# A change to a kernel

A Trainium2 kernel in raw Bass. Each change is traced through the code before it is run; then its result is given, and at the end why.

## The inputs

From the reference program:

~~~python
kernel_name = 'mk_vit_tower_d1_tok_img512_r4_0ab9c4'
~~~

The reference program's inputs, by name, type and shape:

~~~text
x: float32 [128, 3, 224, 224]
L0_tok_W: float32 [128, 2352]
L0_tok_b: float32 [128]
L0_tok_class_token: float32 [1, 128]
L0_tok_pos_embed: float32 [65, 128]
L0_attn_W_c: float32 [256, 128]
L0_ffn_ln_in_g: float32 [128]
L0_ffn_ln_in_b: float32 [128]
L0_ffn_router_w: float32 [128, 16]
L0_ffn_router_b: float32 [16]
L0_ffn_ew1: float32 [16, 128, 512]
L0_ffn_eb1: float32 [16, 512]
L0_ffn_ew2: float32 [16, 512, 128]
L0_ffn_eb2: float32 [16, 128]
L0_ffn_sw1: float32 [128, 256]
L0_ffn_sb1: float32 [256]
L0_ffn_sw2: float32 [256, 128]
L0_ffn_sb2: float32 [128]
L0_ffn_ff_ln_g: float32 [128]
L0_ffn_ff_ln_b: float32 [128]
L0_ffn_ff_w1: float32 [128, 512]
L0_ffn_ff_b1: float32 [512]
L0_ffn_ff_w2: float32 [512, 128]
L0_ffn_ff_b2: float32 [128]
~~~

## The kernel

This version passes the check below. Parts that the changes do not touch are left out, as marked.

~~~python
from contextlib import ExitStack
import numpy as np
import concourse.bass as bass
from concourse import mybir
F32 = mybir.dt.float32
F32R = mybir.dt.float32r
BF16 = mybir.dt.bfloat16
U32 = mybir.dt.uint32
I32 = mybir.dt.int32
ALU = mybir.AluOpType
ACT = mybir.ActivationFunctionType
AX = mybir.AxisListType
P = 128
D = 128
BATCH, CH, IMG, PATCH = 128, 3, 224, 28
NP = IMG // PATCH
SEQ = NP * NP
KROWS = CH * PATCH
PATCH_TILES = BATCH * SEQ // P
TILES = PATCH_TILES + 1
GT = 4
GTOK = GT * P
GIMG = GTOK // SEQ
GROUPS = PATCH_TILES // GT
TOKENS = TILES * P
E, DH, DS = 16, 512, 256
EC, SC = DH // P, DS // P
TOPK = 2
# ... lines 29 to 31 left out
EROWS = 256
EH = EROWS // P
CAP = -(-TOKENS // EROWS) * EROWS + EROWS
EXPERT_TILES = (TOKENS * TOPK + E * (EROWS - 1)) // EROWS
SPARE_TILES = EXPERT_TILES - TOKENS * TOPK // EROWS
ZROWS = E * CAP + SPARE_TILES * EROWS
MAIN = 21
BLOCKS = ((0, 32), (32, 64), (64, KROWS))
EXTRA = PATCH - MAIN
W_TILES = -(-MAIN // 4)
FOURTH = 96
# ... lines 43 to 46 left out
UNITS = QUADS + 1
HALVES = 2
# ... lines 49 to 55 stand in the diff
V_FB1 = V_SB2 + 1
V_FB2 = V_FB1 + EC
V_LG, V_LB, V_FG, V_FB, V_TB = V_FB2 + 1, V_FB2 + 2, V_FB2 + 3, V_FB2 + 4, V_FB2 + 5
V_END = V_TB + 1
def constants():
    c = np.zeros((P, C_END), np.float32)
    c[:, C_ID:C_ID + P] = np.eye(P)
    row = np.arange(P) % SEQ
    c[:, C_MASK:C_MASK + SEQ] = np.arange(SEQ)[None] < row[:, None]
    c[:, C_MASK + SEQ - 1] = 1
    c[:, C_CLS] = row == SEQ - 1
    c[:, C_KEEP] = row != SEQ - 1
    c[:, C_IOTA:C_IOTA + E] = np.arange(E)
# ... lines 69 to 74 stand in the diff
    with ExitStack() as ctx:
        def sb(name, shape, dt=F32):
            return ctx.enter_context(nc.sbuf_tensor(name, shape, dt))
        def sem(name):
# ... lines 79 to 86 stand in the diff
        ident = cst[:, C_ID:C_ID + P]
        mask = cst[:, C_MASK:C_MASK + SEQ]
        iota = cst[:, C_IOTA:C_IOTA + E]
        pref = sb("pref", [P, P], BF16)
        ones = sb("ones", [P, P], BF16)
# ... lines 92 to 95 left out
        pos_t = sb("pos_t", [P, D])
        wp = sb("wp", [P, MAIN, D])
        wc = sb("wc", [P, 2, D])
        rw = sb("rw", [P, E])
# ... lines 100 to 106 stand in the diff
        XZ = XCOLS // 4
        region = sb("region", [P, 2 * XCOLS])
# ... lines 109 to 113 left out
        def carve(n):
            carved[0] += n
            assert carved[0] <= 2 * XCOLS
            return region[:, carved[0] - n:carved[0]]
# ... lines 118 to 124 stand in the diff
        sw1_t = carve(DS)
        sw2_t = carve(SC * D).rearrange("p (c d) -> p c d", c=SC)
        fw1_t = carve(DH)
        fw2_t = carve(EC * D).rearrange("p (c d) -> p c d", c=EC)
        gat = [carve(GT * TOPK * D).rearrange("p (t k d) -> p t k d", t=GT, k=TOPK) for _ in range(2)]
        shs = carve(SC * GTOK).rearrange("p (c r) -> p c r", c=SC)
        shF = carve(GTOK)
        moe = carve(GT * D).rearrange("p (t d) -> p t d", t=GT)
# ... lines 133 to 146 left out
        h4h, h4l, hth, htl = (parts[:, i * GTOK:(i + 1) * GTOK] for i in range(4))
        fw1h, fw1l = (wparts[:, i * DH:(i + 1) * DH] for i in range(2))
        sw1h, sw1l = (wparts[:, 2 * DH + i * DS:2 * DH + (i + 1) * DS] for i in range(2))
        def tm(name):
            return sb(name, [P, GT, D])
# ... lines 152 to 167 stand in the diff
        vecs = rr[0:V_END, 3]
        st = sb("st", [P, GT, 6])
        mv = sb("mv", [P, GT, 2])
# ... lines 171 to 173 left out
        rstd2 = sb("rstd2", [P, 2 * GT])
# ... lines 175 to 185 left out
        i8 = sb("i8", [P, GT, 8], U32)
        i2 = sb("i2", [P, GT * TOPK])
        d18 = sb("d18", [P, GT, E + TOPK])
        oh = sb("oh", [P, GT * TOPK, E])
        m2 = sb("m2", [P, GT, E], BF16)
# ... lines 191 to 202 stand in the diff
        ejt = sb("ejt", [P, 2])
        tj = sb("tj", [P, 1])
# ... lines 205 to 211 stand in the diff
            return bank[b][:, 0:GT * w].rearrange("p (t d) -> p t d", t=GT)
        pa = bank[0]
        t1, t2, s_ps, t3 = tiles_of(2), bank[3], tiles_of(1), bank[5]
        c_ps, w_ps, t4, t5 = bank[2], bank[3], tiles_of(4), bank[5]
        l_ps = bank[6][:, 0:GT * E].rearrange("p (t e) -> p t e", t=GT)
        p_ps = bank[7][:, 0:(GT + 1) * E].rearrange("p (t e) -> p t e", t=GT + 1)
        w_laid, pads_zeroed = sem("w_laid"), sem("pads_zeroed")
        ld_id, ld_const, ld_w = sem("ld_id"), sem("ld_const"), sem("ld_w")
# ... lines 220 to 233 left out
        r_ready, t5_done, hT_ready, l_done = sem("r_ready"), sem("t5_done"), sem("hT_ready"), sem("l_done")
        rs_ready = sem("rs_ready")
        gate_ready, gexp_ready, m2_ready, p_done, pos_ready = (
            sem("gate_ready"), sem("gexp_ready"), sem("m2_ready"), sem("p_done"), sem("pos_ready"))
        dve_step = sem("dve_step")
# ... lines 239 to 246 stand in the diff
        tin_done, h2T_ready, up_done, eh_ready = sem("tin_done"), sem("h2T_ready"), sem("up_done"), sem("eh_ready")
        w1h_ready, w1l_ready, h2h_ready, h2l_ready = sem("w1h_ready"), sem("w1l_ready"), sem("h2h_ready"), sem("h2l_ready")
        down_done, eb2_loaded, yout_ready = sem("down_done"), sem("eb2_loaded"), sem("yout_ready")
# ... lines 250 to 257 stand in the diff
        shd_done, shF_ready, tsh_done, mix_done = sem("shd_done"), sem("shF_ready"), sem("tsh_done"), sem("mix_done")
# ... lines 259 to 267 left out
        def bc(ap, shape):
            return ap.to_broadcast(shape)
        def groups(eng, first, last, body):
            assert (last - first) % 2 == 0
            with eng.Fori(0, (last - first) // 2) as i:
                for j in range(first, first + 2):
                    body(i * 2 + j, j % 2, i + j // 2)
        def one(body, g):
            body(g, g % 2, g // 2)
        def plain(eng):
            eng.sem_inc(wait_carried, 1)
# ... lines 279 to 282 left out
        def block_parts(k, u, n):
            lo, hi = BLOCKS[n]
# ... lines 285 to 287 left out
        def zero_gap(eng, g, b, done):
            w = XCOLS // GIMG
            eng.memset(xb[g][2 * 32:FOURTH, b * w:(b + 1) * w], 0.0).then_inc(done, 1)
        def units_before(g, u):
            return g * (HALVES * UNITS) + u * UNITS
        def zero_tails(eng, first):
            eng.wait_ge(tail_ready, 1)
            with eng.Fori(0, E // 8) as e:
# ... lines 296 to 302 stand in the diff
        def _(sp):
            def load_x(g, k, u):
                for b in range(u * HIMG, (u + 1) * HIMG):
                    if isinstance(g, int) and g < 2:
# ... lines 307 to 309 left out
                    dst = xb[k][0:KROWS].rearrange("p (b n w) -> p b n w", b=GIMG, n=NP)[:, b]
                    for c in range(CH):
                        src = x[bass.ds(g * GIMG + b, 1), c].rearrange("o (n y) w -> y (o n) w", y=PATCH)
                        sp.dma_start(dst[c:KROWS:CH], src).then_inc(x_loaded[k][u], 16)
# ... lines 314 to 316 left out
            def stores(r, k, h, nt=GT):
# ... lines 318 to 322 left out
                sp.dma_start(r_dram[:, bass.ds(tile, nt)], rr[:, 0:nt]).then_inc(r_free, 16)
            sp.dma_start(cst[:, :], consts).then_inc(ld_id, 16)
# ... lines 325 to 328 left out
            load_x(1, 1, 1)
# ... lines 330 to 336 stand in the diff
                reload_x(g + 2, k, 1)
# ... lines 338 to 340 left out
            groups(sp, 2, GROUPS - 2, step)
# ... lines 342 to 346 left out
            def expert_weights(j, n):
                ex = sp.value_load(ejc[0:1, bass.ds(j, 1)], min_val=0, max_val=E - 1)
                sp.wait_ge(w1l_ready, j - 3) if n >= 4 else None
                sp.dma_start(w1b[n % 4], ew1[bass.ds(ex, 1)].rearrange("o d h -> d (o h)")).then_inc(w1_loaded[n % 4], 16)
                sp.wait_ge(down_done, j - 3) if n >= 4 else None
                sp.dma_start(w2b[n % 4], ew2[bass.ds(ex, 1)].rearrange("o (c p) d -> p (o c) d", p=P))\
                  .then_inc(w2_loaded[n % 4], 16)
            def first_row(j):
# ... lines 355 to 362 stand in the diff
                expert_weights(j, n)
# ... lines 364 to 368 left out
            sp.wait_ge(z_free[0], 16 + 16 * TOPK + 16 * TOPK * GT * GROUPS // 2)
            sp.wait_ge(z_free[1], 16 + 16 * TOPK * GT * GROUPS // 2)
            sp.wait_ge(spare_zeroed, 16 * (SPARE_TILES - 2))
# ... lines 372 to 378 left out
            for dst, src in ((sw1_t, sw1), (sw2_t, sw2.rearrange("(c p) d -> p c d", p=P)), (fw1_t, fw1),
                             (fw2_t, fw2.rearrange("(c p) d -> p c d", p=P))):
                sp.dma_start(dst, src).then_inc(w3_loaded, 16)
            for q in range(2):
                sp.dma_start(ht3[q], ht_dram[:, q * GT:(q + 1) * GT].rearrange("p t c -> p (t c)")).then_inc(ht_loaded[q], 16)
            with sp.Fori(1, 1 + GROUPS) as i:
                for n in range(4):
                    expert_loads(i * 4 + n, 4 + n)
                sp.dma_start(r_res[:, bass.ds(i * GTOK - GTOK, GTOK)].rearrange("p (t d) -> p t d", t=GT),
                             r_dram[:, bass.ds(i * GT - GT, GT)]).then_inc(r_loaded, 16)
            sp.dma_start(r_res[:, PATCH_TILES * D:], r_dram[:, PATCH_TILES]).then_inc(r_loaded, 16)
# ... lines 390 to 392 left out
            def load_ht(q, k, n, nt=GT):
                sp.wait_ge(u_done, n)
                sp.dma_start(ht3[k][:, 0:nt * P].rearrange("p (t c) -> p t c", t=nt),
                             ht_dram[:, bass.ds(q * GT, nt)]).then_inc(ht_loaded[k], 16)
            def store_out(q, nt=GT):
                sp.wait_ge(out_ready, q + 2)
                res = r_res.rearrange("p (t d) -> p t d", d=D)
                for t in range(nt):
                    if nt == GT:
                        dst = out[bass.ds(q * GIMG + 2 * t, 2), 1:SEQ + 1]
                    else:
# ... lines 404 to 418 stand in the diff
            sp.wait_ge(out_stored, 16 * TILES)
        @block.scalar
        def _(act):
# ... lines 422 to 432 left out
            for dst, src in loads:
                act.dma_start(dst, src).then_inc(ld_const, 16)
# ... lines 435 to 444 left out
            act.activation(cols[:, :], bank[7][:, 0:V_END], ACT.Copy).then_inc(cols_ready, 1)
            act.wait_ge(setup_t, 2)
            act.activation(xclsT, bank[7][:, P:2 * P], ACT.Copy).then_inc(xclsT_ready, 1)
            act.activation(xs[:, :, SEQ - 1], bank[7][:, P:P + GIMG], ACT.Copy)
            act.wait_ge(cols_ready, 1)
            def copy_units(g, k, lo, hi):
                for n in range(lo, hi):
# ... lines 452 to 457 left out
                    src = half(k, u)
# ... lines 459 to 472 left out
            def take_z(g, k, h, nt=GT):
                if not (isinstance(g, int) and g == 0):
                    act.wait_ge(hT_free, g * 16)
                act.wait_ge(t5_done, g + 1)
                act.activation(hT[:, 0:nt * P], t5[:, 0:nt * P], ACT.Identity, scale=col(V_LG), bias=col(V_LB))\
                   .then_inc(hT_ready, 1)
# ... lines 479 to 488 left out
            def route_b(g, nt=GT):
                act.wait_ge(gate_ready, g + 1)
                act.activation(d18[:, 0:nt], d18[:, 0:nt], ACT.Exp, scale=1.0 / TEMP).then_inc(gexp_ready, 1)
# ... lines 492 to 497 left out
            def take_w(g, nt=GT):
                act.wait_ge(w_done, g + 1)
                act.activation(th[:, 0:nt * P], w_ps[:, 0:nt * P], ACT.Tanh, scale=0.5).then_inc(th_ready, 1)
            def body(g, k, h, ahead=2, nt=GT):
# ... lines 502 to 511 left out
                high(7, 9)
# ... lines 513 to 520 stand in the diff
                    take_patch(g + 1)
# ... lines 522 to 538 left out
            def take_in(j, n):
                act.wait_ge(h2l_ready, j - 1) if n > 1 else None
                act.wait_ge(tin_done, j + 1)
# ... lines 542 to 565 left out
            def silu3(n, b, dst, bias, w):
                act.wait_ge(u_done, n + 1)
                act.activation(dst[:, 0:w], bank[b][:, 0:w], ACT.Silu, bias=bias).then_inc(u_used, 1)
# ... lines 569 to 583 left out
            def ff_out(q, nt=GT):
                act.wait_ge(ffd_done, q + 1)
                act.activation(oF[:, 0:nt * P], bank[4][:, 0:nt * P], ACT.Identity, bias=col(V_FB2)).then_inc(oF_ready, 1)
# ... lines 587 to 589 left out
            act.wait_ge(sb2q_ready, 1)
# ... lines 591 to 596 left out
            def step3(q, k, h, sh3=GT, sh2=GT, z1=GT, now=GT, n=None):
                n = q * 6 + 6 if n is None else n
                if sh3:
                    ht_high(q + 3, 1 - k, h + (k + 3) // 2, sh3)
                ff_silu(q, n, now)
                if sh2:
                    sh_out(q + 2, sh2)
                if z1:
                    z_in(q + 1, z1)
                ff_out(q, now)
                if sh3:
                    sh_silu(q + 3, n + 4, sh3)
# ... lines 609 to 616 left out
        def _(pool):
# ... lines 618 to 624 left out
            def rstd(var_ready, n, dst, var, ready):
                pool.wait_ge(var_ready, n)
                pool.tensor_tensor(dst, var, neghalf[:, 0:var.shape[1]], ALU.pow).then_inc(ready, 1)
# ... lines 628 to 634 stand in the diff
                pool.wait_ge(pos_ready, r + 1)
                plain(pool)
                for t in range(nt):
                    for s in range(TOPK):
                        n = t * TOPK + s
                        pool.indirect_dma_start(z_rows, bass.IndirectOffsetOnAxis(posg[k][:, n:n + 1], 0),
                                                z[k][:, t], None).then_inc(z_free[k], 16)
# ... lines 642 to 650 left out
            groups(pool, 2, GROUPS, step)
# ... lines 652 to 704 stand in the diff
                if n == 0:
                    dve.wait_ge(x_loaded[k][u], h * (16 * HIMG * CH) + 16 * HIMG * CH)
                dst, src = block_parts(k, u, n)
                dve.tensor_copy(dst, src).then_inc(block_moved, 1)
            for n in range(3):
                zero_gap(dve, *DVE_GAPS[n], gap_zeroed_dve)
# ... lines 711 to 721 stand in the diff
            for j, (lo, hi) in enumerate(BLOCKS):
                for c in range(CH):
                    first = lo + (c - lo) % CH
                    rows = len(range(first, hi, CH))
                    y = (first - c) // CH
                    at = FOURTH + first - lo
# ... lines 728 to 737 left out
            dve.wait_ge(ld_id, 16)
# ... lines 739 to 753 left out
            dve.tensor_scalar(var1[:, 0:1], mv[:, 0, 1:2], EPS, None, ALU.add).then_inc(cls_var, 1)
# ... lines 755 to 760 left out
            dve.tensor_scalar(sb2q[:, :], col(V_SB2), SHARED, None, ALU.mult).then_inc(sb2q_ready, 1)
            settle()
            def stats(src, nt, st, mv, link, settle):
                for t in range(nt):
                    ins = dve.bn_stats(st[:, t], src(t))
                settle(link(ins))
                plain(dve)
                for t in range(nt):
                    ins = dve.bn_aggr(mv[:, t], st[:, t])
# ... lines 770 to 776 stand in the diff
            def attend_norm(g, k, link, settle):
                dve.wait_ge(h_ready, g + 1)
                stats(lambda t: h[k][:, t], GT, st, mv, link, settle)
                dve.tensor_scalar(var1[:, :], mv[:, :, 1], EPS, None, ALU.add).then_inc(var1_ready, 1)
            def body(r, k, h_, nt=GT, attn=True, ahead=2):
# ... lines 782 to 787 stand in the diff
                    return m[0]
# ... lines 789 to 802 left out
                if attn:
                    dve.wait_ge(rstd1_ready, r + 1)
                    normalise(xh, h[k], mv, rstd1, GT).then_inc(xh_ready, 1)
# ... lines 806 to 808 left out
                src = h[1 - k][:, 0:nt] if nt == GT else hcls[:, :].unsqueeze(1)
# ... lines 810 to 826 left out
                if attn:
                    dve.wait_ge(xh_ready, r + 1)
                    dve.scalar_tensor_tensor(out=vp[:, :, :], in0=xh[:, :, :], scalar=cst[:, C_KEEP:C_KEEP + 1],
                                             in1=bc(vcls[:, :].unsqueeze(1), [P, GT, D]), op0=ALU.mult,
                                             op1=ALU.add).then_inc(vp_ready, 1)
# ... lines 832 to 835 left out
                    for i in range(2):
                        q = slice(i * SEQ, (i + 1) * SEQ)
                        ins = dve.tensor_tensor(a_bd[q, :, q], s_t[q], bc(rsm[q, :].unsqueeze(2), [SEQ, GT, SEQ]), ALU.mult)
                    ins.then_inc(a_ready, 1)
# ... lines 840 to 845 stand in the diff
                move_next(0)
                move_next(1)
                dve.wait_ge(l_done, r + 1)
                settle(link(dve.tensor_tensor(lg[:, 0:nt], l_ps[:, 0:nt], bc(rb[:, :].unsqueeze(1), [P, nt, E]), ALU.add)))
                plain(dve)
# ... lines 851 to 859 left out
                dve.tensor_tensor(d18[:, 0:nt, E:E + TOPK], m8[:, 0:nt, 0:TOPK], bc(top, [P, nt, TOPK]),
                                  ALU.subtract).then_inc(gate_ready, 1)
                settle(i8_step)
                settle(link(dve.tensor_copy(i2[:, 0:nk].rearrange("p (t k) -> p t k", k=TOPK), i8[:, 0:nt, 0:TOPK])))
                settle(link(dve.tensor_tensor(oh[:, 0:nk], bc(iota.unsqueeze(1), [P, nk, E]),
# ... lines 865 to 870 stand in the diff
                dve.wait_ge(p_done, r + 1)
                base4 = bc(base[:, :].unsqueeze(1), [P, nt, E])
                for s in range(TOPK):
                    ins = dve.tensor_tensor(pp[:, 0:nt, s], p_ps[:, 0:nt], base4, ALU.add)
# ... lines 875 to 878 left out
                link(dve.tensor_tensor(base[:, :], base[:, :], p_ps[:, nt], ALU.add))
                pk = pp[:, 0:nt].rearrange("p t k e -> p (t k) e")
                pp_step = link(dve.tensor_tensor(pk, pk, oh[:, 0:nk], ALU.mult))
                settle(gsm_step)
                w_out = w_all[:, bass.ds(slot, nk)].rearrange("p (t k) -> p t k", k=TOPK)
# ... lines 884 to 890 stand in the diff
                for j in range(len(BLOCKS)):
                    move_block(g, g, 0, u, j)
            body(0, 0, 0, nt=1)
            groups(dve, 1, GROUPS - 3, body)
# ... lines 895 to 899 left out
            dve.tensor_copy(tail[:, :], base[0:1, :]).then_inc(tail_ready, 1)
            n[0] = 0
            def tlink(ins):
                n[0] += 1
                ins.then_inc(tab_step, 1)
                dve.wait_ge(tab_step, n[0])
            ebase = cst[:, C_BASE:C_BASE + E]
            tlink(dve.tensor_tensor(cnt[:, :], base[:, :], ebase, ALU.subtract))
# ... lines 908 to 935 stand in the diff
            def split_w1(j, n, h):
# ... lines 937 to 947 left out
            def step2(j, n, q=0):
# ... lines 949 to 953 left out
                if n >= 1 and not (static and j > EXPERT_TILES):
# ... lines 955 to 957 left out
            split_w1(0, 0, 0)
# ... lines 959 to 967 stand in the diff
                dve.tensor_tensor(low, w, high, ALU.subtract).then_inc(fw_parts, 1)
            with dve.Fori(1, EXPERT_TILES // 4 - 1) as i:
                for n in range(4):
# ... lines 971 to 987 stand in the diff
                add_rows(q, k, 0, nt, mix0_done)
# ... lines 989 to 995 stand in the diff
                dve.wait_ge(mix_done, q + 1)
                for t in range(nt):
                    ins = dve.bn_stats(st[:, t], moe[:, t])
                ins.then_inc(dve_step3, 1)
            def norm(q, nt=GT):
# ... lines 1001 to 1006 left out
                dve.tensor_scalar(var1[:, 0:nt], mv[:, 0:nt, 1], EPS, None, ALU.add).then_inc(var4_ready, 1)
                res = r_res[:, bass.ds(q * GTOK, nt * D)].rearrange("p (t d) -> p t d", t=nt)
                dve.tensor_tensor(res, res, moe[:, 0:nt], ALU.add).then_inc(dve_step3, 1)
# ... lines 1010 to 1012 left out
            def z_out(q, nt=GT):
# ... lines 1014 to 1016 left out
                normalise(z4, moe, mv, rstd1, nt).then_inc(z4_ready, 1)
                step_of(q, 3)
            def out3(q, nt=GT):
                dve.wait_ge(tout3_done, q + 1)
                res = r_res[:, bass.ds(q * GTOK, nt * D)].rearrange("p (t d) -> p t d", t=nt)
                dve.tensor_tensor(res, tiles_of(7)[:, 0:nt], res, ALU.add).then_inc(out_ready, 1)
# ... lines 1023 to 1035 stand in the diff
                    ht_low(q + 3, 1 - k, sh3)
                if m2:
                    mix0(q + 2, k, h_ + 1, m2)
                    mix1(q + 2, k, h_ + 1, m2)
                if m1:
                    h4_low(q + 1, m1)
# ... lines 1042 to 1049 stand in the diff
            mix0(0, 0, 0)
            ht_low(2, 0)
            mix1(0, 0, 0)
# ... lines 1053 to 1069 stand in the diff
            pe.wait_ge(ld_id, 16)
            pe.wait_ge(memset_done, 1)
            pe.wait_ge(w_laid, CH + CH * len(BLOCKS))
            for s in range(MAIN):
                ins = pe.transpose(bank[s // 4][:, (s % 4) * P:(s % 4 + 1) * P], wlaid[:, :, s], ident)
# ... lines 1075 to 1085 left out
            def transposes(dst, src, nt, done):
                for t in range(nt):
                    ins = pe.transpose(dst(t), src(t), ident)
                ins.then_inc(done, 1)
# ... lines 1090 to 1101 left out
            def t_th(g, nt=GT):
                pe.wait_ge(th_ready, g + 1)
# ... lines 1104 to 1110 stand in the diff
                    ins = pe.matmul(l_ps[:, t], hT[:, t * P:(t + 1) * P], rw[:, :], start=True, stop=True)
                ins.then_inc(l_done, 1)
# ... lines 1113 to 1124 left out
            def body(g, k, h, ahead=True, nt=GT):
# ... lines 1126 to 1141 left out
                context(g)
                t_zz(g, k, nt)
# ... lines 1144 to 1151 stand in the diff
            pe.transpose(bank[7][:, 0:V_END], vecs, ident[0:V_END, 0:V_END]).then_inc(setup_t, 1)
            pe.wait_ge(cols_ready, 1)
            pe.wait_ge(xcls_ready, 1)
            pe.transpose(bank[7][:, P:2 * P], xcls, ident).then_inc(setup_t, 1)
            pe.wait_ge(xclsT_ready, 1)
            pe.wait_ge(wp_ready, W_TILES)
            pe.matmul(w_ps[:, 0:P], wc[:, 1], xclsT, start=True, stop=True).then_inc(w_done, 1)
# ... lines 1159 to 1165 left out
            ranks(GROUPS)
            pe.wait_ge(ejt_ready, 1)
# ... lines 1168 to 1179 stand in the diff
                pe.wait_ge(w1l_ready, j + 1)
# ... lines 1181 to 1188 left out
            def down(j, n, h):
                pe.wait_ge(w2_loaded[n % 4], h * 16 + 16)
                if n > 1:
                    pe.wait_ge(yout_ready, j - 1)
# ... lines 1193 to 1240 left out
            def ff_down(q, n, nt, sh2, z1):
                for c in range(EC):
                    pe.wait_ge(u_used, n + c + 1)
                    ins = pe.matmul(bank[4][:, 0:nt * P], fw2_t[:, c], ffs[:, c, 0:nt * P], start=c == 0, stop=c == EC - 1)
                    if c == 0 and sh2:
                        pe.wait_ge(mix0_done, q + 2)
# ... lines 1247 to 1256 left out
            for q in range(3):
                if q > 0:
                    pe.wait_ge(u_used, SC * q)
                sh_up(q, SC * q if q == 0 else SC * q + 1)
                if q < 2:
                    sh_down(q, SC * (q + 1))
                    if q == 1:
                        pe.wait_ge(mix0_done, 1)
                    t_sh(q)
            t_z(0)
            def step3(q, k, h, sh3=GT, sh2=GT, z1=GT, now=GT, n=None):
                n = q * 6 + 6 if n is None else n
                ff_up(q, n, now)
                if sh2:
                    sh_down(q + 2, n, sh2)
                ff_down(q, n, now, sh2, z1)
                if sh3:
                    sh_up(q + 3, n + 4, sh3)
                t_out3(q, now)
# ... lines 1276 to 1301 left out
~~~

## The check

Each version is built for the chip and then run in the instruction-level simulator with its race detector on. The run must end, and the outputs must be finite and agree with the reference within bounds. A version can fail by a data race, a semaphore race, a deadlock, NaN or inf, wrong values, a read of memory that it has not written, or a refusal by the build. The simulator fills memory that was never written with NaN and refuses most reads of bytes that still belong to an earlier tile. The race detector takes semaphore waits and drains, with what follows from them, as order. Queue order serves between TensorE's matmuls and transposes, except in the row-tile case below; on another engine it does not order a compute instruction's write after an earlier compute instruction's read, whatever the distance. It also counts as data races, when nothing orders them, two engines on one PSUM bank and 32-partition quadrant, reads included; two matmuls from different row tiles of one tiling mode into one bank and quadrant; and two Pool instructions in which different Q7 cores both read or both write the same 16 partitions, the cores being counted from each operand's start partition. A wait on an engine's compute instruction covers its earlier compute instructions. Most reads of SBUF or PSUM bytes last written under another tensor's name are refused, padding included.

## Change 1, to the kernel above

~~~diff
--- before.py
+++ after.py
@@ -49,7 +49,9 @@
 HTOK, HIMG = GTOK // HALVES, GIMG // HALVES
 N_LOADS = 18
 C_ID, C_MASK, C_CLS, C_KEEP, C_IOTA, C_PREF, C_BASE, C_TILE = 0, 128, 192, 193, 194, 210, 338, 354
-C_END = C_TILE + 1
+C_TOK, C_NONE = C_TILE + 1, C_TILE + 1 + TILES
+C_END = C_NONE + 2
+ZW = D + 2
 V_EB1, V_EB2 = 0, E * EC
 V_SB1 = V_EB2 + E
 V_SB2 = V_SB1 + SC
@@ -69,6 +71,9 @@
     c[:, C_PREF:C_PREF + P] = np.arange(P)[:, None] < np.arange(P)[None]
     c[:, C_BASE:C_BASE + E] = np.arange(E) * CAP
     c[:, C_TILE] = np.arange(P)
+    c[:, C_TOK:C_TOK + TILES] = TOPK * (np.arange(P)[:, None] * TILES + np.arange(TILES)[None])
+    c[:, C_NONE] = TOPK * (TOKENS + np.arange(P))
+    c[:, C_NONE + 1] = -1
     return c
 def build(nc, consts, x, tok_w, tok_b, cls_tok, pos, w_c, ln_g, ln_b, r_w, r_b, ew1, eb1, ew2, eb2,
           sw1, sb1, sw2, sb2, f_g, f_b, fw1, fb1, fw2, fb2, out):
@@ -79,8 +84,8 @@
             return ctx.enter_context(nc.semaphore(name))
         def dram(name, shape, dt=F32):
             return nc.dram_tensor(name, shape, dt, kind="Internal").ap()
-        z_rows = dram("z_rows", [ZROWS, D])
-        y_rows = dram("y_rows", [EXPERT_TILES * EROWS, D])
+        z_rows = dram("z_rows", [ZROWS, ZW])
+        y_tok = dram("y_tok", [TOPK * (TOKENS + P), D])
         r_dram = dram("r_dram", [P, TILES, D])
         ht_dram = dram("ht_dram", [P, TILES, P])
         cst = sb("cst", [P, C_END])
@@ -100,7 +105,7 @@
         rb = sb("rb", [P, E])
         hcls = sb("hcls", [P, D])
         vcls = sb("vcls", [P, D])
-        pos_all = sb("pos_all", [P, TILES * TOPK])
+        ejb = sb("ejb", [P, EXPERT_TILES])
         w_all = sb("w_all", [P, TILES * TOPK])
         base = sb("base", [P, E])
         XCOLS = GIMG * NP * IMG
@@ -118,7 +123,7 @@
         W = EC * P
         w1b = [carve(W) for _ in range(4)]
         w2b = [carve(W).rearrange("p (c d) -> p c d", c=EC) for _ in range(4)]
-        zin = [carve(EH * D).rearrange("p (h d) -> p h d", h=EH) for _ in range(4)]
+        zin = [carve(EH * ZW).rearrange("p (h d) -> p h d", h=EH) for _ in range(4)]
         h2T = [carve(EROWS) for _ in range(2)]
         ehT = [carve(EC * EROWS).rearrange("p (c r) -> p c r", c=EC) for _ in range(2)]
         yout = [carve(EH * D).rearrange("p (h d) -> p h d", h=EH) for _ in range(2)]
@@ -152,16 +157,14 @@
         h = [tm(f"h{u}") for u in range(2)]
         xh = tm("xh")
         vp = tm("vp")
-        fm = sb("fm", [P, max(4 * GTOK, TILES * TOPK * E)])
+        fm = sb("fm", [P, 4 * GTOK])
         xT, aT, cT, hF = (fm[:, i * GTOK:(i + 1) * GTOK] for i in range(4))
         th = aT
         xs = sb("xs", [P, GIMG, SEQ])
-        past = fm[:, 0:TILES * TOPK * E].rearrange("p (s e) -> p s e", e=E)
-        shift = xs[:, :, :].rearrange("p i s -> p (i s)")[:, 0:TILES * TOPK]
         s_t = sb("s_t", [P, GT, SEQ])
         a_bd = tm("a_bd")
         h2 = tm("h2")
-        z = [tm(f"z{u}") for u in range(2)]
+        z = [sb(f"z{u}", [P, GT, ZW]) for u in range(2)]
         rr = tm("rr")
         hT = sb("hT", [P, GTOK])
         pos0, xcls, xclsT = (rr[:, t] for t in range(3))
@@ -191,12 +194,12 @@
         pp = sb("pp", [P, GT, TOPK, E])
         posf = sb("posf", [P, GT * TOPK])
         posg = [sb(f"posg{u}", [P, GT * TOPK], U32) for u in range(2)]
-        gidx = [sb(f"gidx{u}", [P, GT * TOPK], U32) for u in range(2)]
+        dsti = [sb(f"dsti{u}", [P, EH], U32) for u in range(2)]
         cnt = sb("cnt", [P, E])
         cnti = sb("cnti", [P, E], I32)
         nt = sb("nt", [P, E])
         nti = sb("nti", [P, E], I32)
-        dsh = sb("dsh", [P, E])
+        ejd = sb("ejd", [P, EXPERT_TILES], BF16)
         one_e = sb("one_e", [P, E])
         cum = sb("cum", [P, E])
         cmp = sb("cmp", [P, E])
@@ -205,7 +208,7 @@
         ejc = sb("ejc", [1, EXPERT_TILES], I32)
         rowj = sb("rowj", [1, EXPERT_TILES], I32)
         tail = sb("tail", [1, E], I32)
-        zeros = sb("zeros", [P, EH * D])
+        zeros = sb("zeros", [P, EH * ZW])
         zsrc = zeros[:, :].rearrange("p (h d) -> p h d", h=EH)
         bank = [ctx.enter_context(nc.psum_tensor(f"bank{i}", [P, 512], F32)) for i in range(8)]
         def tiles_of(b, w=D):
@@ -239,8 +242,7 @@
         r_free, hT_free = sem("r_free"), sem("hT_free")
         z_free = [sem(f"z_free{u}") for u in range(2)]
         tab_step, tab_ready, spare_zeroed, tails_zeroed = sem("tab_step"), sem("tab_ready"), sem("spare_zeroed"), sem("tails_zeroed")
-        tail_ready, past_ready, shift_ready, ejt_ready, tej_done = (
-            sem("tail_ready"), sem("past_ready"), sem("shift_ready"), sem("ejt_ready"), sem("tej_done"))
+        tail_ready, ejb_done, ejt_ready, tej_done = sem("tail_ready"), sem("ejb_done"), sem("ejt_ready"), sem("tej_done")
         w1_loaded = [sem(f"w1_loaded{u}") for u in range(4)]
         w2_loaded = [sem(f"w2_loaded{u}") for u in range(4)]
         zin_loaded = [sem(f"zin_loaded{u}") for u in range(4)]
@@ -250,8 +252,8 @@
         y_free = [sem(f"y_free{u}") for u in range(2)]
         w3_loaded, r_loaded = sem("w3_loaded"), sem("r_loaded")
         ht_loaded = [sem(f"ht_loaded{u}") for u in range(2)]
-        idx_ready, sb2q_ready = sem("idx_ready"), sem("sb2q_ready")
-        gathered = [[sem(f"gathered{s}{u}") for u in range(2)] for s in range(TOPK)]
+        sb2q_ready = sem("sb2q_ready")
+        gat_loaded = [sem(f"gat_loaded{u}") for u in range(2)]
         fw_parts, h4l_ready, mix0_done = sem("fw_parts"), sem("h4l_ready"), sem("mix0_done")
         hth_ready, htl_ready = sem("hth_ready"), sem("htl_ready")
         u_done, u_used = sem("u_done"), sem("u_used")
@@ -296,7 +298,7 @@
                 rows = [eng.value_load(tail[0:1, bass.ds(e * 4 + (first + n), 1)], min_val=0, max_val=ZROWS - EROWS)
                         for n in range(4)]
                 for row in rows:
-                    eng.dma_start(z_rows[bass.ds(row, EROWS)].rearrange("(h p) d -> p h d", p=P), zsrc)\
+                    eng.dma_start(z_rows[bass.ds(row, EROWS)].rearrange("(p h) d -> p h d", p=P), zsrc)\
                        .then_inc(tails_zeroed, 16)
         block = ctx.enter_context(nc.Block())
         @block.sync
@@ -330,7 +332,7 @@
             sp.wait_ge(memset_done, 1)
             for s in range(2, SPARE_TILES):
                 at = E * CAP + s * EROWS
-                sp.dma_start(z_rows[at:at + EROWS].rearrange("(h p) d -> p h d", p=P), zsrc).then_inc(spare_zeroed, 16)
+                sp.dma_start(z_rows[at:at + EROWS].rearrange("(p h) d -> p h d", p=P), zsrc).then_inc(spare_zeroed, 16)
             def step(g, k, h, nt=GT):
                 reload_x(g + 2, k, 0)
                 stores(g - 1, 1 - k, h - 1 + k, nt)
@@ -355,8 +357,8 @@
                 return sp.value_load(rowj[0:1, bass.ds(j, 1)], min_val=0, max_val=ZROWS - EROWS)
             def expert_rows(j, n, row=None):
                 row = first_row(j) if row is None else row
-                sp.wait_ge(tin_done, j - 3) if n >= 4 else None
-                sp.dma_start(zin[n % 4], z_rows[bass.ds(row, EROWS)].rearrange("(h p) d -> p h d", p=P))\
+                sp.wait_ge(yout_ready, j - 3) if n >= 4 else None
+                sp.dma_start(zin[n % 4], z_rows[bass.ds(row, EROWS)].rearrange("(p h) d -> p h d", p=P))\
                   .then_inc(zin_loaded[n % 4], 16)
             def expert_loads(j, n):
                 expert_rows(j, n)
@@ -404,15 +406,31 @@
                         dst = out[:, 0]
                     sp.dma_start(dst, res[:, bass.ds(q * GT + t, 1)].rearrange("p o d -> p (o d)"))\
                       .then_inc(out_stored, 16)
+            def load_gat(q, k, nt=GT):
+                if not (isinstance(q, int) and q < 2):
+                    sp.wait_ge(mix_done, q - 1)
+                src = y_tok[0:TOPK * TOKENS].rearrange("(p t k) d -> p t (k d)", p=P, k=TOPK)
+                sp.dma_start(gat[k][:, 0:nt].rearrange("p t k d -> p t (k d)"), src[:, bass.ds(q * GT, nt)])\
+                  .then_inc(gat_loaded[k], 16)
             def step3(q, k, h):
+                load_gat(q + 4, k)
                 store_out(q)
                 load_ht(q + 5, (k + 5) % 2, q * 6 + 12)
-            for q in range(2, 5):
+            load_ht(2, 0, SC)
+            for k in range(2):
+                sp.wait_ge(y_free[k], 16 * EH * (EXPERT_TILES // 2))
+            for q in range(2):
+                load_gat(q, q)
+            for q in range(3, 5):
                 load_ht(q, q % 2, SC * (q - 1))
+            for q in range(2, 4):
+                load_gat(q, q % 2)
             groups(sp, 0, GROUPS - 6, step3)
             one(step3, GROUPS - 6)
+            load_gat(GROUPS - 1, 1)
             store_out(GROUPS - 5)
             load_ht(GROUPS, 0, (GROUPS - 5) * 6 + 12, 1)
+            load_gat(GROUPS, 0, 1)
             for q in range(GROUPS - 4, GROUPS):
                 store_out(q)
             store_out(GROUPS, 1)
@@ -513,8 +531,8 @@
                 take_a(g)
                 high(9, 10)
                 take_c(g)
+                take_z(g, k, h, nt)
                 high(10, 12)
-                take_z(g, k, h, nt)
                 take_r(g, k, h, nt)
                 route_b(g, nt)
                 if ahead:
@@ -628,7 +646,7 @@
             pool.wait_ge(memset_done, 1)
             for u in range(2):
                 at = E * CAP + u * EROWS
-                pool.dma_start(z_rows[at:at + EROWS].rearrange("(h p) d -> p h d", p=P), zsrc).then_inc(z_free[u], 16)
+                pool.dma_start(z_rows[at:at + EROWS].rearrange("(p h) d -> p h d", p=P), zsrc).then_inc(z_free[u], 16)
             rstd(cls_var, 1, rstd1[:, 0:1], var1[:, 0:1], cls_rstd)
             def scatter(r, k, nt=GT):
                 pool.wait_ge(z_ready, r + 1)
@@ -652,53 +670,23 @@
             rstd(var2_ready, GROUPS + 1, rstd2[:, :], var2[:, :], rstd2_ready)
             scatter(GROUPS - 1, 1)
             scatter(GROUPS, 0)
-            pool.wait_ge(past_ready, 1)
-            pool.tensor_tensor(past, past, bc(dsh[:, :].unsqueeze(1), [P, TILES * TOPK, E]), ALU.mult)\
-                .then_inc(shift_ready, 1)
             def store_y(j, n):
                 pool.wait_ge(yout_ready, j + 1)
                 plain(pool)
-                pool.dma_start(y_rows[bass.ds(j * EROWS, EROWS)].rearrange("(h p) d -> p h d", p=P), yout[n % 2])\
-                    .then_inc(y_free[n % 2], 16)
+                for i in range(EH):
+                    pool.indirect_dma_start(y_tok, bass.IndirectOffsetOnAxis(dsti[n % 2][:, i:i + 1], 0),
+                                            yout[n % 2][:, i], None).then_inc(y_free[n % 2], 16)
             store_y(0, 0)
             store_y(1, 1)
             with pool.Fori(1, EXPERT_TILES // 2) as i:
                 for n in range(2):
                     store_y(i * 2 + n, n)
-            for k in range(2):
-                pool.wait_ge(y_free[k], 16 * (EXPERT_TILES // 2))
-            def gather(q, k, s, nt=GT, lo=0):
-                if lo == 0:
-                    if s == 0:
-                        pool.wait_ge(idx_ready, q + 1)
-                    if not (isinstance(q, int) and q < 2):
-                        pool.wait_ge((mix0_done, mix_done)[s], q - 1)
-                    plain(pool)
-                for t in range(lo, nt):
-                    n = t * TOPK + s
-                    pool.indirect_dma_start(gat[k][:, t, s], None, y_rows,
-                                            bass.IndirectOffsetOnAxis(gidx[k][:, n:n + 1], 0)).then_inc(gathered[s][k], 16)
             def norms3(q):
                 rstd(var4_ready, q + 1, rstd1[:, :], var1[:, :], rstd4_ready)
-            def step3(q, k, h, b=GT, a=GT):
-                if b:
-                    gather(q + 2, k, 1, min(b, GT // 2))
-                norms3(q + 1)
-                if b == GT:
-                    gather(q + 2, k, 1, b, GT // 2)
-                if a:
-                    gather(q + 3, 1 - k, 0, a)
-            gather(0, 0, 0)
-            gather(0, 0, 1)
-            gather(1, 1, 0)
-            norms3(0)
-            gather(1, 1, 1)
-            gather(2, 0, 0)
-            step3(0, 0, 0)
-            groups(pool, 1, GROUPS - 3, step3)
-            step3(GROUPS - 3, 1, GROUPS // 2 - 2, a=1)
-            step3(GROUPS - 2, 0, GROUPS // 2 - 1, b=1, a=0)
-            step3(GROUPS - 1, 1, GROUPS // 2 - 1, b=0, a=0)
+            for q in range(2):
+                norms3(q)
+            with pool.Fori(2, GROUPS + 1) as q:
+                norms3(q)
         @block.vector
         def _(dve):
             def move_block(g, k, h, u, n):
@@ -711,11 +699,13 @@
             dve.memset(wlaid, 0.0).then_inc(pads_zeroed, 1)
             dve.memset(ones[:, :], 1.0)
             dve.memset(a_bd[:, :, :], 0.0)
-            dve.memset(zeros[:, :], 0.0)
+            dve.memset(zsrc[:, :, 0:D], 0.0)
             dve.memset(one_e[:, :], 1.0)
             for buf in (var1, var2):
                 dve.memset(buf[:, :], 1.0)
-            dve.memset(rstd2[:, :], 1.0).then_inc(memset_done, 1)
+            dve.memset(rstd2[:, :], 1.0)
+            dve.wait_ge(ld_id, 16)
+            dve.tensor_copy(zsrc[:, :, D:ZW], bc(cst[:, C_NONE:C_NONE + 2].unsqueeze(1), [P, EH, 2])).then_inc(memset_done, 1)
             dve.wait_ge(pads_zeroed, 1)
             dve.wait_ge(ld_w, 16)
             dve.tensor_copy(wlaid[:, 0:KROWS:CH], wnat[:, 0, :, 0:MAIN]).then_inc(w_laid, 1)
@@ -770,7 +760,7 @@
                 settle(link(ins))
             def normalise(dst, src, mv, scale, nt):
                 for t in range(nt):
-                    ins = dve.tensor_scalar(dst[:, t], src[:, t], mv[:, t, 0:1], scale[:, t:t + 1],
+                    ins = dve.tensor_scalar(dst[:, t, 0:D], src[:, t], mv[:, t, 0:1], scale[:, t:t + 1],
                                             ALU.subtract, ALU.mult)
                 return ins
             mask3 = bc(mask.unsqueeze(1), [P, GT, SEQ])
@@ -782,6 +772,7 @@
                 m = [0]
                 nk = nt * TOPK
                 slot = r * nk - nk if nt == GT else PATCH_TILES * TOPK
+                tile = r * GT - GT if nt == GT else PATCH_TILES
                 def link(ins):
                     m[0] += 1
                     ins.then_inc(dve_step, 1)
@@ -840,6 +831,7 @@
                 dve.wait_ge(rstd2_ready, r + 1)
                 dve.wait_ge(z_free[k], h_ * (16 * TOPK * GT) + 16 - (0 if k == 1 or nt == 1 else 16 * TOPK * (GT - 1)))
                 normalise(z[k], h2, mv2, rstd2[:, GT:2 * GT], nt).then_inc(z_ready, 1)
+                dve.tensor_copy(z[k][:, 0:nt, D:D + 1], cst[:, bass.ds(tile + C_TOK, nt)].unsqueeze(2))
                 link(dve.tensor_scalar(rs1[:, 0:nt], rstd2[:, 0:nt], 1.0, None, ALU.add))
                 settle(link(dve.tensor_tensor(rs2[:, 0:nt], mv2[:, 0:nt, 0], rstd2[:, 0:nt], ALU.mult)))
                 dve.tensor_scalar(rs2[:, 0:nt], rs2[:, 0:nt], -1.0, 0.5, ALU.mult, ALU.add).then_inc(rs_ready, 1)
@@ -865,6 +857,7 @@
                                               bc(i2[:, 0:nk].unsqueeze(2), [P, nk, E]), ALU.is_equal)))
                 oh4 = oh[:, 0:nk].rearrange("p (t k) e -> p t k e", k=TOPK)
                 dve.tensor_tensor(m2[:, 0:nt], oh4[:, :, 0], oh4[:, :, 1], ALU.add).then_inc(m2_ready, 1)
+                dve.tensor_copy(z[k][:, 0:nt, D + 1:ZW], i8[:, 0:nt, 0:1])
                 move_next(2)
                 dve.wait_ge(gexp_ready, r + 1)
                 gsm_step = link(dve.tensor_reduce(gsm[:, 0:nt], d18[:, 0:nt, 0:E], AX.X, ALU.add))
@@ -884,7 +877,6 @@
                 dve.tensor_tensor(w_out, d18[:, 0:nt, E:E + TOPK], bc(rgsm[:, 0:nt].unsqueeze(2), [P, nt, TOPK]), ALU.mult)
                 settle(pp_step)
                 settle(link(dve.tensor_reduce(posf[:, 0:nk], pk, AX.X, ALU.add)))
-                dve.tensor_copy(pos_all[:, bass.ds(slot, nk)], posf[:, 0:nk])
                 dve.tensor_copy(posg[k][:, 0:nk], posf[:, 0:nk]).then_inc(pos_ready, 1)
                 assert m[0] == A_STEPS * attn + R_STEPS, m[0]
             for g, u in ((0, 1), (1, 0)):
@@ -908,28 +900,29 @@
             tlink(dve.tensor_scalar(cnti[:, :], cnt[:, :], float(EROWS - 1), None, ALU.add))
             tlink(dve.tensor_scalar(nti[:, :], cnti[:, :], EROWS.bit_length() - 1, None, ALU.arith_shift_right))
             tlink(dve.tensor_copy(nt[:, :], nti[:, :]))
-            tlink(dve.memset(dsh[:, :], 0.0))
-            tlink(dve.tensor_scalar(dsh[:, 1:E], nt[:, 0:E - 1], float(EROWS), float(-CAP), ALU.mult, ALU.add))
             tlink(dve.tensor_tensor_scan(cum[:, :], one_e[:, :], nt[:, :], 0.0, ALU.mult, ALU.add))
             tlink(dve.tensor_scalar(cmp[:, :], cum[:, :], cst[:, C_TILE:C_TILE + 1], None, ALU.is_le))
             tlink(dve.tensor_reduce(ejt[:, 0:1], cmp[:, :], AX.X, ALU.add))
             tlink(dve.tensor_tensor(cmp[:, :], cmp[:, :], nt[:, :], ALU.mult))
             tlink(dve.tensor_reduce(tj[:, :], cmp[:, :], AX.X, ALU.add))
             tlink(dve.tensor_scalar(tj[:, :], tj[:, :], cst[:, C_TILE:C_TILE + 1], float(-EROWS), ALU.subtract, ALU.mult))
+            dve.tensor_scalar(ejd[:, :], ident[:, 0:EXPERT_TILES], ejt[:, 0:1], None, ALU.mult)
             dve.scalar_tensor_tensor(out=ejt[:, 1:2], in0=ejt[:, 0:1], scalar=float(CAP), in1=tj[:, :], op0=ALU.mult,
                                      op1=ALU.add).then_inc(ejt_ready, 1)
             dve.wait_ge(tej_done, 1)
             tlink(dve.tensor_scalar(ejc[:, :], bank[6][0:1, 0:EXPERT_TILES], float(E - 1), None, ALU.min))
             dve.tensor_copy(rowj[:, :], bank[6][0:1, P:P + EXPERT_TILES]).then_inc(tab_ready, 1)
-            grid = [P, TILES * TOPK, E]
-            dve.tensor_tensor(past, bc(pos_all[:, :].unsqueeze(2), grid), bc(ebase.unsqueeze(1), grid), ALU.is_ge)\
-               .then_inc(past_ready, 1)
+            dve.wait_ge(ejb_done, 1)
+            tlink(dve.tensor_copy(ejb[:, :], bank[7][:, 0:EXPERT_TILES]))
             dve.wait_ge(tab_ready, 1)
             def rows_out(j, n, h_):
                 ex = dve.value_load(ejc[0:1, bass.ds(j, 1)], min_val=0, max_val=E - 1)
                 bias = eb2_rows[:, bass.ds(ex * D, D)]
                 if n > 1:
-                    dve.wait_ge(y_free[n % 2], h_ * 16)
+                    dve.wait_ge(y_free[n % 2], h_ * (16 * EH))
+                dve.scalar_tensor_tensor(out=dsti[n % 2][:, :].unsqueeze(2), in0=zin[n % 4][:, :, D + 1:ZW],
+                                         scalar=ejb[:, bass.ds(j, 1)], in1=zin[n % 4][:, :, D:D + 1],
+                                         op0=ALU.is_equal, op1=ALU.add)
                 dve.wait_ge(down_done, j + 1)
                 dve.tensor_tensor(yout[n % 2], bank[5 + n % 2][:, 0:EROWS].rearrange("p (h d) -> p h d", h=EH),
                                   bc(bias.unsqueeze(1), [P, EH, D]), ALU.add).then_inc(yout_ready, 1)
@@ -959,9 +952,6 @@
             split_w1(1, 1, 0)
             for j in range(4):
                 step2(j, j)
-            dve.wait_ge(shift_ready, 1)
-            tlink(dve.tensor_reduce(shift[:, :], past, AX.X, ALU.add))
-            tlink(dve.tensor_tensor(pos_all[:, :], pos_all[:, :], shift[:, :], ALU.add))
             dve.wait_ge(w3_loaded, 64)
             for w, high, low in ((fw1_t, fw1h, fw1l), (sw1_t, sw1h, sw1l)):
                 tlink(dve.tensor_copy(high, w))
@@ -971,17 +961,15 @@
                     step2(i * 4 + n, 4 + n, i - 1)
             for j in range(EXPERT_TILES - 4, EXPERT_TILES + 1):
                 step2(j, j)
-            def copy_idx(q, k, nt=GT):
-                dve.tensor_copy(gidx[k][:, 0:nt * TOPK], pos_all[:, bass.ds(q * (GT * TOPK), nt * TOPK)]).then_inc(idx_ready, 1)
             tsh = tiles_of(6)
             def add_rows(q, k, s, nt, done):
                 for t in range(nt):
                     w = w_all[:, bass.ds(q * (GT * TOPK) + (t * TOPK + s), 1)]
-                    ins = dve.scalar_tensor_tensor(out=moe[:, t], in0=gat[k][:, t, s], scalar=w,
+                    ins = dve.scalar_tensor_tensor(out=moe[:, t], in0=gat[k][:, t, TOPK - 1 - s], scalar=w,
                                                    in1=tsh[:, t] if s == 0 else moe[:, t], op0=ALU.mult, op1=ALU.add)
                 ins.then_inc(done, 1)
             def mix0(q, k, h_, nt=GT):
-                dve.wait_ge(gathered[0][k], h_ * (16 * GT) + 16 * nt)
+                dve.wait_ge(gat_loaded[k], h_ * 16 + 16)
                 dve.wait_ge(tsh_done, q + 1)
                 if not (isinstance(q, int) and q == 0):
                     dve.wait_ge(z4_ready, q)
@@ -989,7 +977,6 @@
             def step_of(q, at):
                 dve.wait_ge(dve_step3, q * DVE_STEPS3 + at)
             def mix1(q, k, h_, nt=GT):
-                dve.wait_ge(gathered[1][k], h_ * (16 * GT) + 16 * nt)
                 dve.wait_ge(mix0_done, q + 1)
                 add_rows(q, k, 1, nt, mix_done)
             def mix_stats(q, nt=GT):
@@ -1023,13 +1010,11 @@
             def ht_low(q, k, nt=GT):
                 dve.wait_ge(hth_ready, q + 1)
                 dve.tensor_tensor(htl[:, 0:nt * P], ht3[k][:, 0:nt * P], hth[:, 0:nt * P], ALU.subtract).then_inc(htl_ready, 1)
-            def step3(q, k, h_, out=GT, m1=GT, m2=GT, m3=GT, sh3=GT):
+            def step3(q, k, h_, out=GT, m1=GT, m2=GT, sh3=GT):
                 if m1:
                     norm(q + 1, m1)
                 if out:
                     out3(q - 1, out)
-                if m3:
-                    copy_idx(q + 3, 1 - k, m3)
                 if m1:
                     z_out(q + 1, m1)
                 if sh3:
@@ -1042,8 +1027,6 @@
                 if m2:
                     mix_stats(q + 2, m2)
             dve.sem_inc(out_ready, 1)
-            copy_idx(0, 0)
-            copy_idx(1, 1)
             dve.wait_ge(r_loaded, 16 * (GROUPS + 1))
             ht_low(0, 0)
             ht_low(1, 1)
@@ -1053,17 +1036,16 @@
             mix_stats(0)
             norm(0)
             z_out(0)
-            copy_idx(2, 0)
             h4_low(0)
             mix0(1, 1, 0)
             mix1(1, 1, 0)
             mix_stats(1)
             step3(0, 0, 0, out=0)
             groups(dve, 1, GROUPS - 3, step3)
-            step3(GROUPS - 3, 1, GROUPS // 2 - 2, m3=1, sh3=1)
-            step3(GROUPS - 2, 0, GROUPS // 2 - 1, m2=1, m3=0, sh3=0)
-            step3(GROUPS - 1, 1, GROUPS // 2 - 1, m1=1, m2=0, m3=0, sh3=0)
-            step3(GROUPS, 0, GROUPS // 2, m1=0, m2=0, m3=0, sh3=0)
+            step3(GROUPS - 3, 1, GROUPS // 2 - 2, sh3=1)
+            step3(GROUPS - 2, 0, GROUPS // 2 - 1, m2=1, sh3=0)
+            step3(GROUPS - 1, 1, GROUPS // 2 - 1, m1=1, m2=0, sh3=0)
+            step3(GROUPS, 0, GROUPS // 2, m1=0, m2=0, sh3=0)
             out3(GROUPS, 1)
         @block.tensor
         def _(pe):
@@ -1104,7 +1086,7 @@
                 transposes(lambda t: t4[:, t], lambda t: th[:, t * P:(t + 1) * P], nt, t4_done)
             def t_zz(g, k, nt=GT):
                 pe.wait_ge(z_ready, g + 1)
-                transposes(lambda t: t5[:, t * P:(t + 1) * P], lambda t: z[k][:, t], nt, t5_done)
+                transposes(lambda t: t5[:, t * P:(t + 1) * P], lambda t: z[k][:, t, 0:D], nt, t5_done)
             def gates(g, k, nt=GT):
                 pe.wait_ge(hT_ready, g + 1)
                 for t in range(nt):
@@ -1144,8 +1126,8 @@
                 patches(9, 10)
                 gates(g, k, nt)
                 patches(10, 12)
+                pe.matmul(w_ps[:, :], wc[:, 1], xT[:, :], start=True, stop=False)
                 ranks(g, nt)
-                pe.matmul(w_ps[:, :], wc[:, 1], xT[:, :], start=True, stop=False)
                 pe.wait_ge(cT_ready, g + 1)
                 pe.matmul(w_ps[:, :], wc[:, 0], cT[:, :], start=False, stop=True).then_inc(w_done, 1)
             pe.wait_ge(ld_const, 16 * N_LOADS)
@@ -1168,12 +1150,13 @@
             for c in range(2):
                 ins = pe.transpose(bank[6][0:1, c * P:(c + 1) * P], ejt[:, c:c + 1], ident)
             ins.then_inc(tej_done, 1)
+            pe.matmul(bank[7][:, 0:EXPERT_TILES], ones[:, :], ejd[:, :], start=True, stop=True).then_inc(ejb_done, 1)
             def t_in(j, n, h):
                 pe.wait_ge(zin_loaded[n % 4], h * 16 + 16)
                 if n > 0:
                     pe.wait_ge(h2T_ready, j)
                 for i in range(EH):
-                    ins = pe.transpose(bank[0][:, i * P:(i + 1) * P], zin[n % 4][:, i], ident)
+                    ins = pe.transpose(bank[0][:, i * P:(i + 1) * P], zin[n % 4][:, i, 0:D], ident)
                 ins.then_inc(tin_done, 1)
             def up(j, n, h):
                 pe.wait_ge(h2l_ready, j + 1)
~~~

### Trace

1. Hunks in order.
   - Constants: C_TOK (65 columns), C_NONE (2 columns), ZW = 130.
   - DRAM: `z_rows` rows widen to 130; `y_rows` becomes `y_tok` [2*(TOKENS+128), 128].
   - SBUF: `ejb` replaces `pos_all`; `zin` takes 260 columns per slot; `fm` shrinks; `past`, `shift`, `dsh` and `gidx` go; `dsti` and `ejd` arrive; `z` and `zeros` widen.
   - Semaphores: `ejb_done` and `gat_loaded` come in; `past_ready`, `shift_ready`, `idx_ready` and `gathered` go.
   - SP: "(p h)" row order, the `zin` reuse wait moves to `yout_ready`, `load_gat` is added.
   - ACT: `take_z` moves before `high(10, 12)`.
   - Pool: `store_y` becomes two indirect scatters; the gathers go; `norms3` is a plain loop.
   - DVE: `zeros` is built in two parts, two columns are added to `z`, `ejd`/`ejb`/`dsti` are computed, `copy_idx` goes.
   - PE: first `w_ps` matmul before `ranks`, `ejb` matmul on bank 7, `[0:D]` slices.

2. Sizes. PATCH_TILES = 64, TILES = 65, TOKENS = 8320, GROUPS = 16. EXPERT_TILES = (16640+4080)//256 = 80, SPARE_TILES = 15. Separate SBUF tensors change in 4-byte columns by +67 (cst), -50, -32 (fm 2080 to 2048), +16 (z), -12, +40-16 and +4, about +17 columns. `region` takes 16 more of 28672 under an assert. Some carves are left out, so that total cannot be formed.

3. Does each routed row reach the right output row? `C_TOK` holds 2*(p*65 + tile). `tile = r * GT - GT` matches `slot`, and the class tile uses 64. A row in expert e's tile gets `(first == e) + 2*token`, so first choice goes to 2t+1 and second to 2t. `load_gat` views rows as "(p t k) d -> p t (k d)", and `add_rows` reads `TOPK - 1 - s`, so weight 0 meets k = 1. All values stay below 16896, exact in fp32. The mapping is consistent.

4. Are the two new `z` columns written before the scatter and safe from the old one? Both copies follow `dve.wait_ge(z_free[k], ...)` and precede the `pos_ready` increment. `scatter` waits on `pos_ready`, which covers earlier DVE work. The `i8` source is behind `settle(i8_step)`. Its rewrite in the next body needs order after this read, and `settle(pp_step)` waits on a later DVE instruction. PE reads only `0:D`, so columns 128 and 129 do not collide with `t_zz`.

5. Pad rows. `zsrc[:, :, D:ZW]` copies 2*(TOKENS+p) and -1 after `wait_ge(ld_id, 16)`, and this instruction now raises `memset_done`. A pad row has first expert -1, which never equals `ejb` (0 to 16, unclamped for spares), so it goes to 2*(8320+q). The largest is 16894 of 16896 rows. Within one DMA (fixed i), rows step by 2 and the tail was written two rows per partition, so q differs between partitions. Indices are therefore unique within a DMA, as the Trainium skill's DMA page asks.

6. Are dummy rows shared between DMAs? Yes. A spare tile sends i = 0 and i = 1 to the same 128 rows, and neighbouring tiles do so again. The DMA page says nothing orders DMAs on one queue except a completion semaphore, and `store_y` has no wait between its two scatters. These rows are never read: `load_gat` takes `y_tok[0:TOPK * TOKENS]`. Values cannot suffer. Whether the detector follows the indices of an indirect destination is not shown; it cannot be charging the whole tensor, since eight `z_rows` scatters per group already go out unordered. This remains an open risk of a data race.

7. `ejb`. `ejd` is `ident[:, 0:80]` times `ejt`, in bf16 with values up to 16, exact. It precedes the `ejt_ready` increment that PE waits on. Ones-matmul on bank 7 gives `ejt[j]` on all partitions, start and stop both set. DVE's earlier reads of `p_ps` are before `ejt_ready`. DVE reads bank 6 while PE writes bank 7, a different bank. In the expert phase PE's `up` waits on `w1l_ready`, which follows the `tlink` copy of `ejb`.

8. `dsti`. DVE reads `zin[n % 4]` in `rows_out` without waiting on `zin_loaded`. `step2(j)` runs `rows_out` for tile j-1 after the previous step. ACT's `take_in` waits on `tin_done`, PE's `t_in` waits on `zin_loaded`, and DVE's low split follows ACT's copy; those split lines are left out, though `h2l_ready` counts one per tile. The chain gives the order. Reuse: SP waits `yout_ready >= j - 3`, meaning tile j-4's `rows_out` is finished, and with it the PE read. `dsti` rewrite is behind `y_free[n % 2] >= h_ * 32`, two scatters of 16 each. First trip n = 0, 1 needs none; tile 2 waits 32.

9. Gather replacement. `y_free[k]` must reach 16*2*40 = 1280; Pool issues 40 tiles per k, two scatters each, so it does. `gat_loaded[k]` rises 16 per load, and `mix0` waits `h_*16+16`. Group 2 reuses slot 0 after `mix_done >= 1`, and `mix_done` covers both add passes.

10. SP order for deadlock. `load_ht(2, 0, 2)` needs only `sh_up(0)`. `load_ht(4)` needs u_done 6, that is `sh_up(2)`, behind `mix0_done >= 1`, whose gat 0 is already issued. `load_gat(2)` needs `mix1(0)`, after `ht_low(2)`, loaded first. Middle, q = 4: `load_gat(8)` needs `mix1(6)` in DVE step 4; `store_out(4)` needs DVE step 5, which uses gat 7 and ht 8, both issued. End: gat 15 needs mix 13 (DVE step 11), ht 16 precedes gat 16, and gat 16 needs mix 14 (step 12). Nothing circles.

11. Pool norms: 2 + 15 = 17, the same as norms 0 to 16 before. The removed `idx_ready` and `gathered` increments have no remaining printed waiter.

12. PE and ACT reorder. `gates(g)` needs `hT_ready` from `take_z`, now earlier on ACT; `patches(10, 12)` follows `gates` on PE, so no cycle. The early `w_ps` matmul writes bank 3, whose flat `t2` and `w_ps` readers appear to be ACT. `gates` waited on `hT_ready`, after `take_a` and `take_c` in ACT's queue, and `th_ready` of the former group closes `take_w`. The `ranks` group uses bank 7, so the open group in bank 3 keeps its bits.

13. Weighing. Values, counts and waits agree everywhere printed. The one real weak place is step 6: unordered duplicate writes to rows no one reads, a data race only if indirect destinations are followed row by row. The riskiest new access otherwise is DVE's `zin` read, closed by `yout_ready` for reuse. The forecast is a pass, with a data race next.

Verdict before the run: it passes the check (chance of passing: 61 in 100).

### Result

The version failed with a data race.

~~~text
RaceCondition: Single-core race (core 0)
WRITE(y_tok) without proper synchronization with prior op WRITE(y_tok) that updates y_free1 to 80, but this WRITE only waited on y_free1 >= 64. Both are SDMA packets (numbered per (queue, engine) ring, over the whole run, in the order their producers registered them): prior is packet #142 on SWDGE queue 0 (qPoolDynamic) engine 0; current is packet #143 on SWDGE queue 0 (qPoolDynamic) engine 0: same ring (engine 0), but no packet from #142 up to (not including) #143 carries DMB or WB, and a bit on the later packet itself orders nothing before it. Remedy: DMB or WB on the earlier packet (or one  [cut]
Prior Instruction I-2961 :  PL DMACopy out=[dt.float32@y_tok_set:[[128, 16896], [1, 128]]] in=[dt.float32@region_set+7952:[[28672, 128], [1, 128]], dt.uint32@dsti1_set:[[2, 128], [1, 1]], R[Pool_last_index_2959]] queue=qPoolDynamic mode=Copy oob_is_err=True cce_op=AluOpType.bypass single_packet=False ant_dge_precooked=False  update:S[y_free1]+=16
Current Instruction I-2964 :  PL DMACopy out=[dt.float32@y_tok_set:[[128, 16896], [1, 128]]] in=[dt.float32@region_set+8080:[[28672, 128], [1, 128]], dt.uint32@dsti1_set+1:[[2, 128], [1, 1]], R[Pool_last_index_2962]] queue=qPoolDynamic mode=Copy oob_is_err=True cce_op=AluOpType.bypass single_packet=False ant_dge_precooked=False  update:S[y_free1]+=16
~~~

## Trying a fix

Step 6 found this: packets #142 and #143 are tile 5's i = 0 and i = 1 scatters (`y_free1` 64 to 80, then 96), sharing dummy rows of `y_tok`. Each tile needs 256 distinct dummies, and neighbouring tiles need order. The message is cut in its remedy.

~~~diff
--- before.py
+++ after.py
@@ -671,5 +671,7 @@
             scatter(GROUPS - 1, 1)
             scatter(GROUPS, 0)
-            def store_y(j, n):
+            def store_y(j, n, h):
+                if not (isinstance(j, int) and j == 0):
+                    pool.wait_ge(y_free[1 - n], h * (16 * EH) + n * (16 * EH))
                 pool.wait_ge(yout_ready, j + 1)
                 plain(pool)
@@ -677,9 +679,9 @@
                     pool.indirect_dma_start(y_tok, bass.IndirectOffsetOnAxis(dsti[n % 2][:, i:i + 1], 0),
                                             yout[n % 2][:, i], None).then_inc(y_free[n % 2], 16)
-            store_y(0, 0)
-            store_y(1, 1)
+            store_y(0, 0, 0)
+            store_y(1, 1, 0)
             with pool.Fori(1, EXPERT_TILES // 2) as i:
                 for n in range(2):
-                    store_y(i * 2 + n, n)
+                    store_y(i * 2 + n, n, i)
             def norms3(q):
                 rstd(var4_ready, q + 1, rstd1[:, :], var1[:, :], rstd4_ready)
@@ -706,5 +708,7 @@
             dve.memset(rstd2[:, :], 1.0)
             dve.wait_ge(ld_id, 16)
-            dve.tensor_copy(zsrc[:, :, D:ZW], bc(cst[:, C_NONE:C_NONE + 2].unsqueeze(1), [P, EH, 2])).then_inc(memset_done, 1)
+            for i in range(EH):
+                dve.tensor_scalar(zsrc[:, i, D:D + 1], cst[:, C_NONE:C_NONE + 1], float(i), None, ALU.add)
+            dve.tensor_copy(zsrc[:, :, D + 1:ZW], bc(cst[:, C_NONE + 1:C_NONE + 2].unsqueeze(1), [P, EH, 1])).then_inc(memset_done, 1)
             dve.wait_ge(pads_zeroed, 1)
             dve.wait_ge(ld_w, 16)
~~~

A pad at offset r from the zeroed start now goes to 16640 + r, with r from 0 to 255, so a tile's two scatters share no row and the last index is 16895 of 16896. Tile j waits for both scatters of tile j-1: 32i on `y_free[1]` for even tiles, 32i + 32 on `y_free[0]` for odd ones. No tensor grows and no wait circles. The remaining risk is a second fault hidden behind this race. Chance of passing: 77 in 100.

The patched version passed the check.

The run confirms that no race remains for the checker; the patched version was not run on a chip. The patch cures the fault, but with more order than needed: distinct rows part a tile's two scatters, while the wait on the previous tile also holds back full tiles that share no dummy row. It gives up the overlap of neighbouring tiles' scatters; separate dummy rows per slot, with `y_tok` 256 rows longer, should keep it. Neither half was tested alone.

## Why change 1 failed

The deciding rule, in the message and the Trainium skill's DMA page, is that one ring does not order two DMAs' writes. Before the change the old `y_rows` stores went to distinct rows, so they needed no order between them. `c[:, C_NONE] = TOPK * (TOKENS + np.arange(P))` gives 128 dummy rows for padding, and both halves of `zeros` on a partition carry the same one.

On a chip the old overlap should be harmless (not run): `load_gat` reads only `y_tok[0:TOPK * TOKENS]`. Only the checker objects.

The trace in hindsight. Step 6 found the pair: "A spare tile sends i = 0 and i = 1 to the same 128 rows", with no wait between. It then went astray by leaving as an open risk whether "the detector follows the indices of an indirect destination", which step 13 weighed below a pass.

Its own argument already pointed to an answer. The passing kernel issues eight `z_rows` scatters per group unordered, so the whole tensor is not charged. Those go to distinct positions; the new padding does not. That the dummy rows are never read answers only the question of wrong values.

Step 6 named spare tiles first. The reported tile is the third on slot 1; the 16640 routed rows fill at least 65 tiles before any spare one, so it is the partly filled last tile of an expert. The uniqueness in step 5 holds within one DMA but says nothing about the next. The patched version extends it to both scatters of a tile and puts a wait between tiles.

To carry over. When padding in an indirect scatter is sent to shared dummy rows, check uniqueness across every pair of DMAs with no completion wait between them, as well as within one DMA. That the rows are never read protects the values, not the race check.
